# A change to a kernel

A Trainium2 kernel in raw Bass for eight cores. Each change is traced through the code before it is run; then its result is given, and at the end why.

## The inputs

From the reference program:

~~~python
kernel_name = 'mk_decoder_postln_d1_seqx_r8_95b9ea'
~~~

The reference program's inputs, by name, type and shape, before any split over the cores:

~~~text
x: float32 [16, 56, 256]
ctx_2048: float32 [16, 1500, 256]
mask_BxS2_ik0: int32 [16, 1500]
L0_attn_Wq: float32 [256, 256]
L0_attn_bq: float32 [256]
L0_attn_Wk: float32 [256, 128]
L0_attn_bk: float32 [128]
L0_attn_Wv: float32 [256, 128]
L0_attn_bv: float32 [128]
L0_attn_Wo: float32 [256, 256]
L0_attn_bo: float32 [256]
L0_attn_Wr: float32 [256, 16]
L0_attn_br: float32 [16]
L0_xattn_Wq: float32 [256, 256]
L0_xattn_bq: float32 [256]
L0_xattn_Wk: float32 [256, 256]
L0_xattn_bk: float32 [256]
L0_xattn_Wv: float32 [256, 256]
L0_xattn_bv: float32 [256]
L0_xattn_Wo: float32 [256, 256]
L0_xattn_bo: float32 [256]
L0_xattn_ln_gamma: float32 [256]
L0_xattn_ln_beta: float32 [256]
L0_xattn_residual_scale: float32 []
L0_ffn_weight_up: float32 [1024, 256]
L0_ffn_weight_down: float32 [256, 1024]
L0_ffn_norm_weight: float32 [256]
L0_ffn_gamma: float32 [256]
~~~

## The kernel

This version passes the check below. Parts that the changes do not touch are left out, as marked.

~~~python
from contextlib import ExitStack
import numpy as np
import concourse.bass as bass
from concourse import mybir
F32 = mybir.dt.float32
F32R = mybir.dt.float32r
BF16 = mybir.dt.bfloat16
I32 = mybir.dt.int32
ALU = mybir.AluOpType
ACT = mybir.ActivationFunctionType
AX = mybir.AxisListType
CORES = 8
BATCH, SEQ, D = 16, 56, 256
B = BATCH // CORES
CTX = 1500
NH, HD = 16, 16
NKV = 8
HID = 1024
SLOT = 64
KD = D // 128
HB = HID // 128
HG = 4
HN = HID // HG
CT = 125
NT = CTX // CT
NCH = 3
CH = CTX // NCH
TPC = NT // NCH
CHUNKS = B * NCH
PIECES = 2 + TPC
PAIR = 2 * SEQ
HQ = 4 * SEQ
CYCLES = B * NT // 2
RING = 4
PR = 4
CR = 3
CS = 4
WP = 4
HC = CH // 2
BEFORE = 17
LATE = (2, 1, 2, 1, 2, 1, 1, 1, 2, 2, 2, 2)
DOWN_MAGNITUDES = (0, 1, 1, 2)
FIRST_LATE = 3
LOWS = {4: 2, 5: 4}
SUMS_AT = 3
TERNARY_AT = (5, 5, 6, 6, 7, 9, 9, 10)
FINISH_AT = (7, 8)
LATE_ROWS_AT = 3
GAIN_AT = 8
WARM_FIRST, WARM_OUT, WARM_NORM = 11, 3, 23
SCALE = float(HD) ** -0.5
CLIP = 50.0
EXP_MAX = float(np.exp(np.float64(CLIP)))
EXP_MIN = float(np.exp(np.float64(-CLIP)))
NEG = -1e30
MAGIC = 1.5 * 2.0 ** 23
QB = 127.0
R_BV1, R_BO1 = 384, 512
R_BO2, R_LNG, R_LNB, R_NW, R_FG, R_LATE = 0, 256, 512, 768, 1024, 1280
K_ID, K_DH, K_COS, K_SIN = 0, 128, 144, 160
C_BQ2, C_BK2, C_BV2, C_BR, C_RS = 176, 178, 180, 182, 183
C_HALF, C_BQ2H = 184, 186
K_ALL = 188
L_K, L_V = KD * 32, KD * 32 + K_ALL
L_ALL = L_V + KD * 128
F_QK, F_ALL = KD * 128, KD * 512
H_ALL = KD * D + KD * HC
def spread(ap, axis, n):
    ap = ap.unsqueeze(axis)
    shape = list(ap.shape)
    shape[axis] = n
    return ap.to_broadcast(shape)
def build(nc, x, first, consts, values_0, ctx_0b, w_k, ctx_in, mask, w_o, w_q2, w_o2, w_up, w_down,
          rows_early, rows_late, out):
    with ExitStack() as ctx:
        def sb(name, shape, dt=F32):
            return ctx.enter_context(nc.sbuf_tensor(name, shape, dt))
        def sem(name):
            return ctx.enter_context(nc.semaphore(name))
        SC = ctx.enter_context(nc.psum_tensor("SC", [128, 3, 2, 512], F32))
        A = [ctx.enter_context(nc.psum_tensor(f"A{i}", [128, 512], F32)) for i in range(2)]
        W = [SC[:, 2, i, :] for i in range(2)]
        ring = [W[0], W[1], A[0], A[1]]
        S = [SC[:, i // 2, i % 2, :] for i in range(4)]
# ... lines 85 to 87 left out
        kc = consts_sb[:, L_K:L_V]
        wv1 = consts_sb[:, L_V:L_ALL].rearrange("p (k n) -> p k n", k=KD)
        ident = kc[:, K_ID:K_ID + 128]
        d2 = kc[:, C_HALF:C_HALF + 2]
        dh = kc[0:SLOT, K_DH:K_DH + 16]
        rl = sb("rl", [128, R_LATE])
        sgam, lng_rs = (rl[:, r:r + D] for r in (R_FG, R_LNG))
        ones = sb("ones", [128, 128])
        warm_w = sb("warm_w", [128, 128], BF16)
        half = sb("half", [128, 1])
        neg_half = sb("neg_half", [128, 1])
# ... lines 99 to 107 left out
        wscale = sb("wscale", [128, 2])
        wpos = sb("wpos", [128, 2])
        wneg = sb("wneg", [128, 2])
        nbr = sb("nbr", [128, 1])
        rs = sb("rs", [128, 1])
        rs2 = sb("rs2", [128, 1])
        mski = sb("mski", [CT, B * NT], I32)
        mscale = sb("mscale", [CT, B * NT])
        mbias = sb("mbias", [CT, B * NT])
        x1 = sb("x1", [128, D])
        x1b = sb("x1b", [128, D])
        o2T = sb("o2T", [128, KD, 128])
# ... lines 120 to 124 left out
        with ExitStack() as lent:
            def early(name, shape, dt=F32):
                return lent.enter_context(nc.sbuf_tensor(name, shape, dt))
# ... lines 128 to 154 left out
            st_rec = early("st_rec", [128, NH])
            st_wide = early("st_wide", [128, D])
            recT = early("recT", [128, D])
            stats1 = early("stats1", [128, 6])
            mv1 = early("mv1", [128, 2])
            table = early("table", [128, 1])
            eps1 = early("eps1", [128, 1])
            rstd1 = early("rstd1", [128, 1])
        xTt = first_sb[:, 0:F_QK].rearrange("p (k n) -> p k n", k=KD)
        w1 = first_sb[:, F_QK:F_ALL].rearrange("p (k n) -> p k n", k=KD)
# ... lines 165 to 169 left out
        P = [sb(f"P{i}", [CT, NH * SEQ]) for i in range(PR)]
        swapped = sb("swapped", [128, KD, SEQ])
        rec = sb("rec", [128, KD, SEQ])
        num = sb("num", [128, KD, SEQ])
        num_high = sb("num_high", [128, KD, SEQ])
        small = sb("small", [128, 36])
        stats2, mv2, stats3, mv3, stats4, mv4 = (
            small[:, o:o + n] for o, n in ((0, 6), (6, 2), (8, 6), (14, 2), (16, 6), (22, 2)))
        eps, eps3, rstd, rstd3, root, scale3 = (small[:, 24 + i:25 + i] for i in range(6))
        umax, least, unit, quant, s5 = (small[:, 30 + i:31 + i] for i in range(5))
        rows = craw[:, 0, :, :, :].rearrange("p h k n -> p (h k n)")
        dl, x2 = (rows[:, D * i:D * i + D] for i in range(2))
        rows_2 = craw[:, 1, :, :, :].rearrange("p h k n -> p (h k n)")
        xn, ffn, y3 = (rows_2[:, D * i:D * i + D] for i in range(3))
# ... lines 184 to 197 left out
        wq2_in = sem("wq2_in")
# ... lines 199 to 202 left out
        rl_in = sem("rl_in")
        y_out = sem("y_out")
        set_ones = sem("set_ones")
        set_den = sem("set_den")
        set_warm = sem("set_warm")
        set_cols = sem("set_cols")
        set_zero = sem("set_zero")
# ... lines 210 to 214 left out
        w_sums = sem("w_sums")
        w_means = sem("w_means")
        w_bounds = sem("w_bounds")
        w_below = sem("w_below")
        w_ternary = sem("w_ternary")
        sgam_ready = sem("sgam_ready")
        gain_ready = sem("gain_ready")
# ... lines 222 to 253 left out
        y1_ready = sem("y1_ready")
        y1_stats = sem("y1_stats")
        y1_aggr = sem("y1_aggr")
        y1_eps = sem("y1_eps")
        y1_rstd = sem("y1_rstd")
        y1_normed = sem("y1_normed")
        x1T_ready = sem("x1T_ready")
# ... lines 261 to 277 left out
        num_steps = sem("num_steps")
        o2_ready = sem("o2_ready")
        d3_ready = sem("d3_ready")
        t_steps = sem("t_steps")
        x1b_ready = sem("x1b_ready")
        eps_ready = sem("eps_ready")
        pow_done = sem("pow_done")
        x2_kept = sem("x2_kept")
        s5_ready = sem("s5_ready")
# ... lines 287 to 296 left out
        y3_steps = sem("y3_steps")
        y3_ready = sem("y3_ready")
        VALUES = range(2, PIECES)
        ORDER = [(n, r) for n in range(3) for r in ((*VALUES, 0, 1) if n < 2 else (0, 1, *VALUES))]
        ORDER += [(3, 0), (3, 1), (3, 2), (3, 3), (4, 0), (3, 4), (3, 5), (4, 1), (5, 0), (5, 1),
                  *((n, r) for n in (4, 5) for r in VALUES)]
        BY_VECTOR = len(ORDER) - 2
        RINGS = [i % RING if i < BEFORE else i % 2 for i in range(len(ORDER))]
        def between(c):
            return BEFORE + sum(LATE[:c]), BEFORE + sum(LATE[:c + 1])
        def chunk_in(n):
            return c_in[(n - 1) % CR], 16 * ((n - 1) // CR) + 16
        def high_made(n):
            return (chi_ready, n) if n < FIRST_LATE else (chi_late_ready, n - FIRST_LATE + 1)
        def raw(n):
            return craw[:, (n - 1) % CR, :, :, :]
        def bank_of(i):
            return ring[RINGS[i]]
        def last_piece(ring_bank, end):
            return max((j for j in range(end) if RINGS[j] == ring_bank), default=None)
        def k_count(i):
            return sum(r < 2 for _, r in ORDER[:i + 1])
        def v_count(i):
            return sum(r >= 2 for _, r in ORDER[:i + 1])
        def hT_group(part, g):
            n = HB // HG
            return hT[part][:, n * g:n * g + n, :].rearrange("p k n -> p (k n)")
        def steps_at(c, cycles):
            return [step for step, cycle in enumerate(cycles) if cycle == c]
        def ternary_part(i, part):
            n = KD * HID // WP
            return (up_raw, down_raw)[i], slice(n * part, n * part + n)
        def at(n, r):
            return ORDER.index((n, r))
        def chunk_end(n):
            return max(at(n, r) for r in range(PIECES)) + 1
        block = ctx.enter_context(nc.Block())
        @block.sync
        def _(sp):
            def chunk(n):
                if n > CR:
                    sp.wait_ge(clo_ready, n - CR)
                sp.dma_start(raw(n), ctx_in[n - 1, :, :, :, :]).then_inc(c_in[(n - 1) % CR], 16)
            sp.dma_start(first_sb[:, :], first).then_inc(first_in, 16)
            sp.dma_start(consts_sb[:, :], consts).then_inc(consts_in, 16)
            sp.dma_start(half0[:, :], values_0).then_inc(half_in[0], 16)
            sp.dma_start(half1[:, :, :], ctx_0b).then_inc(half_in[1], 16)
            sp.dma_start(wk_raw[:, :], w_k).then_inc(wk_in, 16)
            chunk(1)
            chunk(2)
            sp.dma_start(wo[:, :, :], w_o).then_inc(wo_in, 16)
            sp.dma_start(xt[:, :], x).then_inc(x_in, 16)
            sp.dma_start(re[:, :], rows_early[R_BO1:R_BO1 + D].partition_broadcast(128)).then_inc(re_in, 16)
            chunk(3)
            sp.dma_start(wq2[:, :, :], w_q2).then_inc(wq2_in, 16)
            sp.dma_start(mski[:, :], mask).then_inc(mask_in, 16)
            sp.dma_start(up_raw[:, :], w_up).then_inc(up_in, 16)
            sp.dma_start(down_raw[:, :], w_down).then_inc(down_in, 16)
            chunk(4)
            sp.dma_start(rl[:, :], rows_late.partition_broadcast(128)).then_inc(rl_in, 16)
            sp.dma_start(wo2[:, :, :], w_o2).then_inc(wo2_in, 16)
            chunk(5)
            sp.wait_ge(y3_ready, 1)
            sp.dma_start(out[0, :, :], y3[0:SEQ, :]).then_inc(y_out, 16)
            sp.wait_ge(y_out, 16 * B)
        @block.tensor
        def _(te):
            def queries_keys():
                te.wait_ge(first_in, 16)
                for k in range(KD):
                    te.matmul(S[2][:, 0:384], xTt[:, k, :], w1[:, k, :], start=k == 0, stop=False)
                te.wait_ge(set_ones, 1)
                te.wait_ge(brow_in, 16)
                te.matmul(S[2][:, 0:384], ones[0:1, :], brow[0:1, 0:384], start=False, stop=True).then_inc(qk_ready, 1)
            def route():
                te.wait_ge(consts_in, 16)
                for b in range(B):
                    for k in range(KD):
                        mm = te.matmul(A[0][32 * b:32 * b + 32, 0:SLOT], w1r[:, k, :],
                                       xTt[:, k, SLOT * b:SLOT * b + SLOT], start=k == 0, stop=k == KD - 1)
                mm.then_inc(route_ready, 1)
            def turn_queries_keys():
                te.wait_ge(roped, 1)
                for j in range(2):
                    mm = te.transpose(S[0][:, 128 * j:128 * j + 128], qkr[:, 128 * j:128 * j + 128], ident)
                mm.then_inc(qT_ready, 1)
                te.transpose(S[1][:, 0:128], qkr[:, 256:384], ident).then_inc(kT_ready, 1)
            def self_scores():
                te.wait_ge(qT_copied, 1)
                te.wait_ge(kbd_ready, 1)
                for j in range(2):
                    for b in range(B):
                        for rg in range(4):
                            rows_g = slice(32 * rg, 32 * rg + 32)
                            mm = te.matmul(S[rg][SLOT * b:SLOT * b + SLOT, PAIR * j:PAIR * j + PAIR],
                                           qT[rows_g, j, SLOT * b:SLOT * b + SLOT], kbd[rows_g, b, :, :],
                                           start=j == 0, stop=False)
                mm.then_inc(s1_dots, 1)
# ... lines 395 to 408 left out
            def self_values():
                for b in range(B):
                    for k in range(KD + 1):
                        for j in range(2):
                            o = A[1][SLOT * j:SLOT * j + SLOT, 128 * b:128 * b + 128]
                            if k < KD:
                                te.matmul(o, xTt[:, k, SLOT * b:SLOT * b + SLOT], wv1[:, k, :], start=k == 0, stop=False)
                            else:
                                mm = te.matmul(o, ones[0:1, 0:SLOT], brow[0:1, R_BV1:R_BO1], start=False, stop=True)
                mm.then_inc(v1_ready, 1)
            def turn_exponentials():
                te.wait_ge(s1_sub, 2)
                te.wait_ge(p1_exp, 2)
                for g in range(NKV):
                    mm = te.transpose(S[g // 4][:, 128 * (g % 4):128 * (g % 4) + 128],
                                      pe[:, 128 * g:128 * g + 128], ident)
                    if g % 4 == 3:
                        mm.then_inc(pT_ready, 1)
            def self_products():
                te.wait_ge(pTa_copied, 1)
                te.wait_ge(pTb_copied, 1)
                for g in range(NKV):
                    for b in range(B):
                        c = 128 * (g // 4) + SLOT * b
                        mm = te.matmul(S[0][32 * (g % 4):32 * (g % 4) + 32, c:c + SLOT], vbd[:, b, g, :],
                                       pT[:, g, SLOT * b:SLOT * b + SLOT], start=True, stop=True)
                mm.then_inc(oT_ready, 1)
            def turn_reciprocals():
                te.wait_ge(p1_wide, 1)
                for h in range(2):
                    mm = te.matmul(S[2][:, 128 * h:128 * h + 128], st_wide[:, 128 * h:128 * h + 128], ident, start=True, stop=True)
                mm.then_inc(recT_ready, 1)
            def self_project():
                te.wait_ge(wo_in, 16)
                te.wait_ge(oT_copied, 1)
                for k in range(KD):
                    mm = te.matmul(S[1][:, 0:D], oT[:, k, :], wo[:, k, :], start=k == 0, stop=k == KD - 1)
                mm.then_inc(o1_ready, 1)
            def turn_rows():
                te.wait_ge(y1_normed, 1)
                for j in range(KD):
                    mm = te.transpose(S[2][:, 128 * j:128 * j + 128], x1[:, 128 * j:128 * j + 128], ident)
                mm.then_inc(x1T_ready, 1)
            def cross_queries():
                te.wait_ge(wq2_in, 16)
                te.wait_ge(x1T_copied, 1)
                for j in range(KD):
                    for k in range(KD):
                        mm = te.matmul(S[3 - 3 * j][:, 0:128], wq2[:, k, 128 * j:128 * j + 128],
                                       x1T[:, k, :], start=k == 0, stop=k == KD - 1)
                    mm.then_inc(q2_ready, 1)
            products = ((0, 0), (1, 0), (0, 1))
            def bank_free(ring_bank, end=len(ORDER)):
                before = last_piece(ring_bank, end)
                if before is not None:
                    if ORDER[before][1] < 2:
                        te.wait_ge(k_ready, k_count(before))
                    else:
                        te.wait_ge(v_ready, v_count(before))
# ... lines 468 to 501 left out
            def parts(first, last, steps):
                for s in steps:
                    for i in range(first, last):
                        product(i, s)
            def pieces(first, last):
                for i in range(first, last):
                    parts(i, i + 1, range(3))
# ... lines 509 to 548 left out
                                           start=i == 0 and k == e == 0, stop=i == NT - 1 and k == e == 1)
                mm.then_inc(pv_done, 1)
            def out_bias():
                te.wait_ge(rl_in, 16)
                te.wait_ge(wo2_in, 16)
                te.wait_ge(num_steps, 2)
                te.matmul(A[0][:, 0:D], ones[0:1, :], rl[0:1, R_BO2:R_BO2 + D], start=True, stop=False)
                for k in range(KD):
                    te.matmul(A[0][:, 0:D], spread(kc[:, C_BV2 + k], 1, 128), wo2[:, k, :], start=False, stop=False)
            def out_project():
                te.wait_ge(num_steps, 3)
                for k in range(KD):
                    te.wait_ge(o2_ready, k + 1)
                    mm = te.matmul(A[0][:, 0:D], o2T[:, k, :], wo2[:, k, :], start=False, stop=k == KD - 1)
                mm.then_inc(d3_ready, 1)
            def keep_warm(bank, n):
                for _ in range(n):
                    te.matmul(bank[:, 0:512], warm_w[:, :], spread(warm_w[:, :], 1, 4), start=True, stop=True)
# ... lines 567 to 623 left out
            def turn(g):
                te.wait_ge(h_ready, g + 1)
                for k in range(HN // 128):
                    mm = te.transpose(turned[g][:, 128 * k:128 * k + 128], th[:, HN * g + 128 * k:HN * g + 128 * k + 128],
                                      ident)
                mm.then_inc(hT_ready, 1)
            def down(g, part):
                te.wait_ge((hThi_ready, hTlo_ready)[part], g + 1)
                for k in range(HB // HG * g, HB // HG * (g + 1)):
                    mm = te.matmul(W[1][:, 0:D], hT[part][:, k, :], wdn[:, k, :],
                                   start=part == 0 and k == 0, stop=part == 1 and k == HB - 1)
                return mm
# ... lines 636 to 645 left out
        def _(se):
            def split_weights(i):
                hi, r = ((wv[0], wv_raw), (wk[0], wk_raw[:, :]))[i]
                se.wait_ge((half_in[0], wk_in)[i], 16)
                se.copy(hi[:, :, :].rearrange("p k n -> p (k n)"), r).then_inc(whi_ready, 1)
            def self_values(j):
                rows_j = slice(SLOT * j, SLOT * j + SLOT)
                se.wait_ge(set_zero, 4)
                se.wait_ge(v1_ready, 1)
                se.copy(vbd[rows_j, :, :, HD * j:HD * j + HD].rearrange("p b g d -> p (b g) d"),
                        A[1][rows_j, 0:D].rearrange("p (h d) -> p h d", d=HD)).then_inc(vbd_ready, 1)
            def take_piece(i):
                n, r = ORDER[i]
                b, c = divmod(n, NCH)
                bank = bank_of(i)
                se.wait_ge(piece_ready, i + 1)
                if r < 2:
                    se.activation(kst[b][:, r, CH * c:CH * c + CH], bank[:, 0:CH], ACT.Identity,
                                  bias=kc[:, C_BK2 + r:C_BK2 + r + 1]).then_inc(k_ready, 1)
                else:
                    se.copy(v2[b][0:CT, TPC * c + r - 2, :, 0:4:3, :],
                            bank[0:CT, 0:D].rearrange("p (g e d) -> p g e d", e=2, d=HD)).then_inc(v_ready, 1)
            def take_pieces(first, last):
                for i in range(first, last):
                    take_piece(i)
            def split_high(n):
                arrived, count = chunk_in(n)
                se.wait_ge(arrived, count)
                se.copy(chi[:, n % CS, :, :, :], raw(n)).then_inc(chi_ready, 1)
            def magnitudes(part):
                n = KD * HID // WP
                cols = slice(n * part, n * part + n)
                se.wait_ge(up_in, 16)
                se.activation(wup[:, :, :].rearrange("p k n -> p (k n)")[:, cols], up_raw[:, cols], ACT.Abs,
                              accum_out=wsum[:, 0, part:part + 1]).then_inc(w_abs, 1)
            def self_exponentials(j):
                se.wait_ge(s1_sub, j + 1)
                se.activation(pe4[:, :, j, :], pe4[:, :, j, :], ACT.Exp, scale=SCALE).then_inc(p1_exp, 1)
            def exponentials(t):
                se.wait_ge(s2_ready, t // 2 + 1)
                if t >= PR:
                    se.wait_ge(pv_done, t - PR + 1)
                n = HQ * (t % 2)
                o = P[t % PR][:, :].rearrange("p (g n) -> p g n", g=4)
                for q0, q1 in ((0, PAIR), (PAIR, HQ)) if t == B * NT - 1 else ((0, HQ),):
                    se.activation(o[:, :, q0:q1], S4[0:CT, :, n + q0:n + q1], ACT.Exp, bias=mbias[:, t:t + 1],
                                  scale=mscale[:, t:t + 1]).then_inc(p2_exp, 1)
# ... lines 693 to 729 left out
            for e in range(2):
                se.activation(qbd[:, :, 1, e, :], src, ACT.Identity, bias=kc[:, C_BQ2H + e:C_BQ2H + e + 1],
                              scale=kc[:, C_HALF + e:C_HALF + e + 1]).then_inc(qbd_ready[1], 1)
            take_pieces(15, 16)
            magnitudes(3)
# ... lines 735 to 741 left out
            se.wait_ge(den_steps, 6)
            se.wait_ge(num_steps, 3)
            for e, o in enumerate((num, num_high)):
                se.activation(o[:, :, :], blocks[:, e], ACT.Identity, scale=kc[:, C_HALF + e:C_HALF + e + 1])\
                  .then_inc(num_steps, 1)
            se.wait_ge(xqT_ready, 1)
            se.activation(xqT[:, 0, :], W[0][:, 0:128], ACT.Identity, bias=neg_magic[:, :]).then_inc(xqT_copied[0], 1)
            se.wait_ge(s5_ready, 1)
            for g in range(HG):
                se.wait_ge(up_ready, g + 1)
                se.activation(th[:, HN * g:HN * g + HN], S[g][:, 0:HN], ACT.Tanh, scale=s5).then_inc(tanh_ready, 1)
            for g in range(HG):
                se.wait_ge(hT_ready, g + 1)
                se.copy(hT_group(0, g), turned[g][:, 0:HN]).then_inc(hThi_ready, 1)
            se.wait_ge(y3_ready, 1)
            se.dma_start(out[1, :, :], y3[SLOT:SLOT + SEQ, :]).then_inc(y_out, 16)
        @block.gpsimd
        def _(ge):
            ge.memset(ones[:, :], 1.0).then_inc(set_ones, 1)
            ge.memset(neg_half[:, :], -0.5).then_inc(set_ones, 1)
            ge.memset(neg_magic[:, :], -MAGIC).then_inc(set_ones, 1)
            ge.memset(half[:, :], 0.5).then_inc(set_ones, 1)
            for b in range(B):
                ge.memset(v2[b][:, :, :, 1:3, :], 1.0).then_inc(set_den, 1)
            def weights_low(i):
                hi, lo, r = ((wv[0], wv[1], wv_raw), (wk[0], wk[1], wk_raw[:, :]))[i]
                ge.wait_ge(whi_ready, i + 1)
                ge.tensor_tensor(lo[:, :, :].rearrange("p k n -> p (k n)"), r,
                                 hi[:, :, :].rearrange("p k n -> p (k n)").bitcast(F32), ALU.subtract)\
                  .then_inc(wlo_ready, 1)
            ge.wait_ge(consts_in, 16)
            ge.tensor_copy(sel[:, :, :], spread(dh, 2, SLOT)).then_inc(sel_ready, 1)
            ge.wait_ge(half_in[0], 16)
            ge.tensor_copy(chi[:, 0, 0, :, :], c0_raw[0]).then_inc(chi0_ready[0], 1)
            weights_low(0)
            ge.wait_ge(chi0_ready[1], 1)
            ge.tensor_tensor(clo[:, 0, 1, :, :], c0_raw[1], chi[:, 0, 1, :, :].bitcast(F32), ALU.subtract)\
              .then_inc(clo0_ready[1], 1)
            weights_low(1)
            ge.wait_ge(x_in, 16)
            ge.wait_ge(re_in, 16)
            ge.wait_ge(s1_sub, 2)
            ge.tensor_tensor(xb[:, :], xt[:, :], re[:, :], ALU.add).then_inc(xb_ready, 1)
            ge.wait_ge(set_ones, 2)
            ge.wait_ge(y1_eps, 1)
            ge.tensor_tensor(rstd1[:, :], eps1[:, :], neg_half[:, :], ALU.pow).then_inc(y1_rstd, 1)
            def late_high(n):
                arrived, count = chunk_in(n)
                ge.wait_ge(arrived, count)
                if n >= CS:
                    ge.wait_ge(piece_ready, chunk_end(n - CS))
                ge.tensor_copy(chi[:, n % CS, :, :, :], raw(n)).then_inc(chi_late_ready, 1)
            ge.wait_ge(y1_normed, 1)
            for n in range(FIRST_LATE, CHUNKS):
                late_high(n)
            for o, of, power, s in ((rstd, eps, neg_half, 1), (root, eps, half, 2), (scale3, eps, neg_half, 2),
                                    (rstd3, eps3, neg_half, 3), (rstd, eps, neg_half, 4)):
                ge.wait_ge(eps_ready, s)
                ge.tensor_tensor(o, of, power[:, :], ALU.pow).then_inc(pow_done, 1)
        @block.vector
        def _(ve):
            heads = "p (h d) -> p h d"
            def split_low(n):
                ve.wait_ge(*high_made(n))
                if n >= CS:
                    ve.wait_ge(piece_ready, chunk_end(n - CS))
                ve.tensor_tensor(clo[:, n % CS, :, :, :], raw(n),
                                 chi[:, n % CS, :, :, :].bitcast(F32), ALU.subtract).then_inc(clo_ready, 1)
            def down_magnitudes(part):
                ve.wait_ge(down_in, 16)
                _, cols = ternary_part(1, part)
                ve.tensor_reduce(wsum[:, 1, part:part + 1], down_raw[:, cols], AX.X, ALU.add,
                                 apply_absolute_value=True).then_inc(w_abs, 1)
            sig = [0]
            def sig_step(ins):
                sig[0] += 1
                ins.then_inc(sig_steps, 1)
            def sig_wait():
                ve.wait_ge(sig_steps, sig[0])
            def route(part):
# ... lines 822 to 832 left out
                else:
                    sig_wait()
                    ve.tensor_scalar(negm[:, :], sg[2][:, 0:SEQ], 0.0, NEG, ALU.is_ge, ALU.mult).then_inc(negm_ready, 1)
            def ternary(step):
                i, part = divmod(step, WP)
                r, cols = ternary_part(i, part)
                o = (wup, wdn)[i][:, :, :].rearrange("p k n -> p (k n)")[:, cols]
                below = o if i == 0 else o.bitcast(F32)
                if step == 0:
                    ve.wait_ge(w_bounds, 2)
                ve.tensor_scalar(o, r[:, cols], wneg[:, i:i + 1], None, ALU.is_lt).then_inc(w_below, 1)
                ve.wait_ge(w_below, step + 1)
                ve.scalar_tensor_tensor(o, r[:, cols], wpos[:, i:i + 1], below, ALU.is_gt, ALU.subtract)\
                  .then_inc(w_ternary, 1)
            def queries():
                src = S[3][:, 0:128].rearrange("p (b q) -> p b q", b=B)[:, :, 0:SEQ]
                ve.wait_ge(q2_ready, 1)
                for e in range(2):
                    ve.tensor_scalar(qbd[:, :, 0, e, :], src, kc[:, C_BQ2:C_BQ2 + 1], kc[:, C_HALF + e:C_HALF + e + 1],
                                     ALU.add, ALU.mult).then_inc(qbd_ready[0], 1)
# ... lines 853 to 857 left out
            ve.wait_ge(consts_in, 16)
            ve.tensor_scalar(nbr[:, :], kc[:, C_BR:C_BR + 1], -1.0, None, ALU.mult).then_inc(set_cols, 1)
            ve.wait_ge(qk_ready, 1)
            q3 = S[2][:, 0:384].rearrange(heads, d=HD)
# ... lines 862 to 868 left out
            ve.wait_ge(rope_sin, 2)
            ve.tensor_tensor(qkr[:, :], qkr[:, :], rcos[:, :], ALU.add).then_inc(roped, 1)
            route(0)
            ve.wait_ge(kT_ready, 1)
# ... lines 873 to 881 left out
            for j in range(2):
# ... lines 883 to 887 left out
                ve.tensor_tensor(pe4[:, :, j, :].rearrange("p (r e) k -> p r e k", e=2), s3, spread(top, 3, SEQ),
                                 ALU.subtract).then_inc(s1_sub, 1)
            split_low(1)
            ve.wait_ge(p1_exp, 2)
            ve.tensor_reduce(st_sum[:, :], pe3, AX.X, ALU.add).then_inc(p1_sum, 1)
            ve.wait_ge(p1_sum, 1)
            ve.reciprocal(st_rec[:, :], st_sum[:, :]).then_inc(p1_rec, 1)
# ... lines 895 to 901 left out
            ve.wait_ge(xb_ready, 1)
            ve.tensor_tensor(y1, S[1][:, 0:D], xb[:, :], ALU.add).then_inc(y1_ready, 1)
            ve.wait_ge(y1_ready, 1)
            ve.bn_stats(stats1[:, :], y1).then_inc(y1_stats, 1)
            ve.wait_ge(y1_stats, 1)
            ve.bn_aggr(mv1[:, :], stats1[:, :]).then_inc(y1_aggr, 1)
            ve.wait_ge(y1_aggr, 1)
            ve.tensor_scalar(eps1[:, :], mv1[:, 1:2], 1e-5, None, ALU.add).then_inc(y1_eps, 1)
            ve.wait_ge(mask_in, 16)
            ve.tensor_scalar(mbias[:, :], mski[:, :], 0.5, None, ALU.is_gt).then_inc(set_mask, 1)
            ve.wait_ge(set_mask, 1)
            ve.tensor_scalar(mscale[:, :], mbias[:, :], SCALE, None, ALU.mult).then_inc(mask_read, 1)
            ve.wait_ge(y1_rstd, 1)
            ve.tensor_scalar(x1[:, :], y1, mv1[:, 0:1], rstd1[:, :], ALU.subtract, ALU.mult).then_inc(y1_normed, 1)
            ve.wait_ge(mask_read, 1)
            ve.tensor_scalar(mbias[:, :], mbias[:, :], CLIP, -CLIP, ALU.mult, ALU.add).then_inc(set_mask, 1)
            ve.tensor_scalar(rs[:, :], kc[:, C_RS:C_RS + 1], 0.0, 0.3, ALU.max, ALU.min).then_inc(set_cols, 1)
            queries()
            split_low(3)
            def late_rows():
                ve.wait_ge(rl_in, 16)
                ve.wait_ge(set_cols, 2)
                ve.tensor_scalar(lng_rs, lng_rs, rs[:, :], None, ALU.mult).then_inc(gain_ready, 1)
                ve.tensor_tensor(rs2[:, :], rs[:, :], rs[:, :], ALU.mult).then_inc(gain_ready, 1)
                ve.wait_ge(y1_normed, 1)
                ve.tensor_tensor(x1b[:, :], x1[:, :], rl[:, R_LNB:R_LNB + D], ALU.add).then_inc(x1b_ready, 1)
            def finish(b, part):
                blocks = A[b][:, 0:2 * PAIR].rearrange("p (k e q) -> p e k q", k=KD, e=2)
                low, high = (kc[:, C_HALF + e:C_HALF + e + 1] for e in range(2))
                if part == 0:
                    ve.wait_ge(pv_done, NT * (b + 1))
                    ve.tensor_scalar(swapped[:, :, :], blocks[:, 1], low, None, ALU.mult).then_inc(den_steps, 1)
                    ve.wait_ge(den_steps, 4 * b + 1)
                    ve.scalar_tensor_tensor(swapped[:, :, :], blocks[:, 0], high, swapped[:, :, :],
                                            ALU.mult, ALU.add).then_inc(den_steps, 1)
                    ve.wait_ge(den_steps, 4 * b + 2)
                    ve.stream_shuffle(rec[:, :, :], swapped[:, :, :], [(i + HD) % 32 for i in range(32)])\
                      .then_inc(den_steps, 1)
                    ve.tensor_scalar(num[:, :, :], blocks[:, 0], low, None, ALU.mult).then_inc(num_steps, 1)
                else:
                    ve.wait_ge(den_steps, 4 * b + 3)
                    ve.reciprocal(rec[:, :, :], rec[:, :, :]).then_inc(den_steps, 1)
                    ve.wait_ge(num_steps, 3 * b + 1)
                    ve.scalar_tensor_tensor(num[:, :, :], blocks[:, 1], high, num[:, :, :], ALU.mult, ALU.add)\
                      .then_inc(num_steps, 1)
                    ve.wait_ge(den_steps, 4 * b + 4)
                    ve.wait_ge(num_steps, 3 * b + 2)
                    ve.tensor_tensor(o2T[:, :, SLOT * b:SLOT * b + SEQ], num[:, :, :], rec[:, :, :], ALU.mult)\
                      .then_inc(num_steps, 1)
            def take_last(i):
                n, r = ORDER[i]
                b, c = divmod(n, NCH)
                ve.wait_ge(piece_ready, i + 1)
                ve.tensor_copy(v2[b][0:CT, TPC * c + r - 2, :, 0:4:3, :],
                               bank_of(i)[0:CT, 0:D].rearrange("p (g e d) -> p g e d", e=2, d=HD)).then_inc(v_last_ready, 1)
            for c in range(CYCLES):
# ... lines 958 to 970 left out
                if c == SUMS_AT + 1:
# ... lines 972 to 977 left out
                    ve.wait_ge(w_means, 2)
                    ve.tensor_scalar(wpos[:, :], wscale[:, :], 0.5, None, ALU.mult).then_inc(w_bounds, 1)
                    ve.tensor_scalar(wneg[:, :], wscale[:, :], -0.5, None, ALU.mult).then_inc(w_bounds, 1)
                if c == LATE_ROWS_AT:
                    late_rows()
                if c == GAIN_AT:
                    ve.tensor_scalar(sgam, sgam, wscale[:, 1:2], None, ALU.mult)\
# ... lines 985 to 991 left out
            ve.wait_ge(pv_done, B * NT)
            ve.tensor_scalar(swapped[:, :, :], blocks[:, 1], low, None, ALU.mult).then_inc(den_steps, 1)
            ve.wait_ge(den_steps, 5)
            ve.scalar_tensor_tensor(swapped[:, :, :], blocks[:, 0], high, swapped[:, :, :], ALU.mult, ALU.add)\
              .then_inc(den_steps, 1)
            ve.wait_ge(den_steps, 6)
            ve.stream_shuffle(rec[:, :, :], swapped[:, :, :], [(i + HD) % 32 for i in range(32)]).then_inc(den_steps, 1)
            ve.wait_ge(den_steps, 7)
            ve.reciprocal(rec[:, 0, :], rec[:, 0, :]).then_inc(den_steps, 1)
            ve.wait_ge(num_steps, 5)
            ve.tensor_tensor(num[:, :, :], num[:, :, :], num_high[:, :, :], ALU.add).then_inc(num_steps, 1)
            ve.wait_ge(den_steps, 8)
            ve.wait_ge(num_steps, 6)
            ve.tensor_tensor(o2T[:, 0, SLOT:SLOT + SEQ], num[:, 0, :], rec[:, 0, :], ALU.mult).then_inc(o2_ready, 1)
            ve.reciprocal(rec[:, 1, :], rec[:, 1, :]).then_inc(den_steps, 1)
            ve.wait_ge(den_steps, 9)
            ve.tensor_tensor(o2T[:, 1, SLOT:SLOT + SEQ], num[:, 1, :], rec[:, 1, :], ALU.mult).then_inc(o2_ready, 1)
            steps = [0]
            def step(ins):
                steps[0] += 1
                ins.then_inc(t_steps, 1)
            def wait_steps():
                ve.wait_ge(t_steps, steps[0])
            ve.wait_ge(gain_ready, 2)
            ve.wait_ge(x1b_ready, 1)
            ve.wait_ge(d3_ready, 1)
            step(ve.bn_stats(stats2, A[0][:, 0:D]))
            wait_steps()
            step(ve.bn_aggr(mv2, stats2))
            wait_steps()
            ve.tensor_scalar(eps, mv2[:, 1:2], rs2[:, :], 1e-5, ALU.mult, ALU.add).then_inc(eps_ready, 1)
            step(ve.scalar_tensor_tensor(dl, A[0][:, 0:D], mv2[:, 0:1], lng_rs, ALU.subtract, ALU.mult))
            wait_steps()
            ve.wait_ge(pow_done, 1)
            step(ve.scalar_tensor_tensor(x2, dl, rstd, x1b[:, :], ALU.mult, ALU.add))
            wait_steps()
            step(ve.bn_stats(stats3, x2))
            wait_steps()
            step(ve.bn_aggr(mv3, stats3))
            wait_steps()
            mean, var = mv3[:, 0:1], mv3[:, 1:2]
            ve.tensor_scalar(eps, var, 1.0 + 1e-6, 1e-11, ALU.mult, ALU.add).then_inc(eps_ready, 1)
            step(ve.scalar_tensor_tensor(xn, x2, mean, rl[:, R_NW:R_NW + D], ALU.subtract, ALU.mult))
            ve.tensor_scalar(eps3, var, 1e-5, None, ALU.add).then_inc(eps_ready, 1)
            wait_steps()
            step(ve.tensor_reduce(umax, xn, AX.X, ALU.max, apply_absolute_value=True))
            ve.wait_ge(pow_done, 2)
            step(ve.tensor_scalar(least, root, 1e-8, None, ALU.mult))
            wait_steps()
            step(ve.tensor_scalar(unit, umax, least, 1.0 / QB, ALU.max, ALU.mult))
            wait_steps()
            step(ve.reciprocal(quant, unit))
            wait_steps()
            ve.tensor_scalar(xn, xn, quant, MAGIC, ALU.mult, ALU.add).then_inc(xq_ready, 1)
            ve.wait_ge(sgam_ready, 1)
            ve.wait_ge(w_bounds, 2)
            ve.wait_ge(pow_done, 3)
            ve.tensor_scalar(s5, unit, scale3, wpos[:, 0:1], ALU.mult, ALU.mult).then_inc(s5_ready, 1)
            ve.wait_ge(xqT_ready, 2)
            ve.tensor_scalar(xqT[:, 1, :], W[1][:, 0:128], -MAGIC, None, ALU.add).then_inc(xqT_copied[1], 1)
            ve.wait_ge(pow_done, 4)
            ve.tensor_scalar(x2, x2, mean, rstd3, ALU.subtract, ALU.mult).then_inc(x2_kept, 1)
            for g in range(HG):
                ve.wait_ge(tanh_ready, g + 1)
                units = th[:, HN * g:HN * g + HN]
                ve.scalar_tensor_tensor(units, units, 1.0, S[g][:, 0:HN], ALU.add, ALU.mult).then_inc(h_ready, 1)
            for g in range(HG):
                ve.wait_ge(hThi_ready, g + 1)
                ve.tensor_tensor(hT_group(1, g), turned[g][:, 0:HN], hT_group(0, g).bitcast(F32), ALU.subtract)\
                  .then_inc(hTlo_ready, 1)
            ve.wait_ge(s5_ready, 1)
            ve.wait_ge(x2_kept, 1)
            ve.wait_ge(dn_ready, 1)
            ve.scalar_tensor_tensor(ffn, W[1][:, 0:D], s5, sgam, ALU.mult, ALU.mult).then_inc(y3_steps, 1)
            ve.wait_ge(y3_steps, 1)
            ve.scalar_tensor_tensor(y3, x2, 2.0, ffn, ALU.mult, ALU.add).then_inc(y3_steps, 1)
            ve.wait_ge(y3_steps, 2)
            ve.bn_stats(stats4, y3).then_inc(y3_steps, 1)
            ve.wait_ge(y3_steps, 3)
            ve.bn_aggr(mv4, stats4).then_inc(y3_steps, 1)
            ve.wait_ge(y3_steps, 4)
            ve.tensor_scalar(eps, mv4[:, 1:2], 1e-5, None, ALU.add).then_inc(eps_ready, 1)
            ve.wait_ge(pow_done, 5)
            ve.tensor_scalar(y3, y3, mv4[:, 0:1], rstd, ALU.subtract, ALU.mult).then_inc(y3_ready, 1)
def kernel(**inputs):
    import concourse.bacc as bacc
    from concourse.bass_utils import run_bass_kernel_spmd
    a = {k: np.asarray(v) for k, v in inputs.items()}
    def by_partition(w):
        return w.reshape(-1, 128, w.shape[1]).transpose(1, 0, 2)
    def flat(w):
        return by_partition(w).reshape(128, -1)
# ... lines 1084 to 1093 left out
    for b in range(B):
        r = slice(SLOT * b, SLOT * b + SEQ)
        consts[r, K_COS:K_COS + HD] = np.tile(np.cos(freqs), 2)
# ... lines 1097 to 1128 left out
    for core in range(CORES):
# ... lines 1130 to 1136 left out
    args = [nc.dram_tensor(f"in_{k}", feeds[0][f"in_{k}"].shape, mybir.dt.from_np(feeds[0][f"in_{k}"].dtype),
                           kind="ExternalInput").ap() for k in names]
    out = nc.dram_tensor("out", (B, SEQ, D), F32, kind="ExternalOutput").ap()
# ... lines 1140 to 1143 left out
~~~

## The check

Each version is built for the chip and then run in the instruction-level simulator with its race detector on. The run must end, and the outputs must be finite and agree with the reference within bounds. A version can fail by a data race, a semaphore race, a deadlock, NaN or inf, wrong values, a read of memory that it has not written, or a refusal by the build. The simulator fills memory that was never written with NaN and refuses most reads of bytes that still belong to an earlier tile.

## Change 1, to the kernel above

~~~diff
--- before.py
+++ after.py
@@ -55,6 +55,7 @@
 NEG = -1e30
 MAGIC = 1.5 * 2.0 ** 23
 QB = 127.0
+LEAST = 1e-8
 R_BV1, R_BO1 = 384, 512
 R_BO2, R_LNG, R_LNB, R_NW, R_FG, R_LATE = 0, 256, 512, 768, 1024, 1280
 K_ID, K_DH, K_COS, K_SIN = 0, 128, 144, 160
@@ -91,7 +92,7 @@
         d2 = kc[:, C_HALF:C_HALF + 2]
         dh = kc[0:SLOT, K_DH:K_DH + 16]
         rl = sb("rl", [128, R_LATE])
-        sgam, lng_rs = (rl[:, r:r + D] for r in (R_FG, R_LNG))
+        sgam, lng, bo2 = (rl[:, r:r + D] for r in (R_FG, R_LNG, R_BO2))
         ones = sb("ones", [128, 128])
         warm_w = sb("warm_w", [128, 128], BF16)
         half = sb("half", [128, 1])
@@ -108,9 +109,10 @@
         wscale = sb("wscale", [128, 2])
         wpos = sb("wpos", [128, 2])
         wneg = sb("wneg", [128, 2])
+        whalf = sb("whalf", [128, 1])
         nbr = sb("nbr", [128, 1])
         rs = sb("rs", [128, 1])
-        rs2 = sb("rs2", [128, 1])
+        stats = sb("stats", [128, 3, 9])
         mski = sb("mski", [CT, B * NT], I32)
         mscale = sb("mscale", [CT, B * NT])
         mbias = sb("mbias", [CT, B * NT])
@@ -155,10 +157,8 @@
             st_rec = early("st_rec", [128, NH])
             st_wide = early("st_wide", [128, D])
             recT = early("recT", [128, D])
-            stats1 = early("stats1", [128, 6])
             mv1 = early("mv1", [128, 2])
             table = early("table", [128, 1])
-            eps1 = early("eps1", [128, 1])
             rstd1 = early("rstd1", [128, 1])
         xTt = first_sb[:, 0:F_QK].rearrange("p (k n) -> p k n", k=KD)
         w1 = first_sb[:, F_QK:F_ALL].rearrange("p (k n) -> p k n", k=KD)
@@ -172,11 +172,10 @@
         rec = sb("rec", [128, KD, SEQ])
         num = sb("num", [128, KD, SEQ])
         num_high = sb("num_high", [128, KD, SEQ])
-        small = sb("small", [128, 36])
-        stats2, mv2, stats3, mv3, stats4, mv4 = (
-            small[:, o:o + n] for o, n in ((0, 6), (6, 2), (8, 6), (14, 2), (16, 6), (22, 2)))
-        eps, eps3, rstd, rstd3, root, scale3 = (small[:, 24 + i:25 + i] for i in range(6))
-        umax, least, unit, quant, s5 = (small[:, 30 + i:31 + i] for i in range(5))
+        small = sb("small", [128, 22])
+        stats3, mv2, mv3, mv4 = (small[:, o:o + n] for o, n in ((0, 6), (6, 2), (8, 2), (10, 2)))
+        stats1, stats2, stats4 = (stats[:, i, :] for i in range(3))
+        eps, eps3, rstd, rstd3, least, scale3, umax, unit, quant, s5 = (small[:, 12 + i:13 + i] for i in range(10))
         rows = craw[:, 0, :, :, :].rearrange("p h k n -> p (h k n)")
         dl, x2 = (rows[:, D * i:D * i + D] for i in range(2))
         rows_2 = craw[:, 1, :, :, :].rearrange("p h k n -> p (h k n)")
@@ -203,6 +202,7 @@
         rl_in = sem("rl_in")
         y_out = sem("y_out")
         set_ones = sem("set_ones")
+        set_eps = sem("set_eps")
         set_den = sem("set_den")
         set_warm = sem("set_warm")
         set_cols = sem("set_cols")
@@ -215,6 +215,7 @@
         w_sums = sem("w_sums")
         w_means = sem("w_means")
         w_bounds = sem("w_bounds")
+        w_half = sem("w_half")
         w_below = sem("w_below")
         w_ternary = sem("w_ternary")
         sgam_ready = sem("sgam_ready")
@@ -254,7 +255,6 @@
         y1_ready = sem("y1_ready")
         y1_stats = sem("y1_stats")
         y1_aggr = sem("y1_aggr")
-        y1_eps = sem("y1_eps")
         y1_rstd = sem("y1_rstd")
         y1_normed = sem("y1_normed")
         x1T_ready = sem("x1T_ready")
@@ -279,6 +279,8 @@
         o2_ready = sem("o2_ready")
         d3_ready = sem("d3_ready")
         t_steps = sem("t_steps")
+        d3_aggr = sem("d3_aggr")
+        x2_aggr = sem("x2_aggr")
         x1b_ready = sem("x1b_ready")
         eps_ready = sem("eps_ready")
         pow_done = sem("pow_done")
@@ -549,10 +551,10 @@
                                            start=i == 0 and k == e == 0, stop=i == NT - 1 and k == e == 1)
                 mm.then_inc(pv_done, 1)
             def out_bias():
-                te.wait_ge(rl_in, 16)
+                te.wait_ge(gain_ready, 2)
                 te.wait_ge(wo2_in, 16)
                 te.wait_ge(num_steps, 2)
-                te.matmul(A[0][:, 0:D], ones[0:1, :], rl[0:1, R_BO2:R_BO2 + D], start=True, stop=False)
+                te.matmul(A[0][:, 0:D], ones[0:1, :], bo2[0:1, :], start=True, stop=False)
                 for k in range(KD):
                     te.matmul(A[0][:, 0:D], spread(kc[:, C_BV2 + k], 1, 128), wo2[:, k, :], start=False, stop=False)
             def out_project():
@@ -761,6 +763,8 @@
             ge.memset(neg_half[:, :], -0.5).then_inc(set_ones, 1)
             ge.memset(neg_magic[:, :], -MAGIC).then_inc(set_ones, 1)
             ge.memset(half[:, :], 0.5).then_inc(set_ones, 1)
+            ge.memset(stats[:, :, 6:8], 0.0).then_inc(set_eps, 1)
+            ge.memset(stats[:, :, 8:9], D * 1e-5).then_inc(set_eps, 1)
             for b in range(B):
                 ge.memset(v2[b][:, :, :, 1:3, :], 1.0).then_inc(set_den, 1)
             def weights_low(i):
@@ -782,9 +786,8 @@
             ge.wait_ge(re_in, 16)
             ge.wait_ge(s1_sub, 2)
             ge.tensor_tensor(xb[:, :], xt[:, :], re[:, :], ALU.add).then_inc(xb_ready, 1)
-            ge.wait_ge(set_ones, 2)
-            ge.wait_ge(y1_eps, 1)
-            ge.tensor_tensor(rstd1[:, :], eps1[:, :], neg_half[:, :], ALU.pow).then_inc(y1_rstd, 1)
+            ge.wait_ge(y1_aggr, 1)
+            ge.tensor_tensor(rstd1[:, :], mv1[:, 1:2], neg_half[:, :], ALU.pow).then_inc(y1_rstd, 1)
             def late_high(n):
                 arrived, count = chunk_in(n)
                 ge.wait_ge(arrived, count)
@@ -794,10 +797,15 @@
             ge.wait_ge(y1_normed, 1)
             for n in range(FIRST_LATE, CHUNKS):
                 late_high(n)
-            for o, of, power, s in ((rstd, eps, neg_half, 1), (root, eps, half, 2), (scale3, eps, neg_half, 2),
-                                    (rstd3, eps3, neg_half, 3), (rstd, eps, neg_half, 4)):
-                ge.wait_ge(eps_ready, s)
-                ge.tensor_tensor(o, of, power[:, :], ALU.pow).then_inc(pow_done, 1)
+            ge.wait_ge(d3_aggr, 1)
+            ge.tensor_tensor(rstd, mv2[:, 1:2], neg_half[:, :], ALU.pow).then_inc(pow_done, 1)
+            ge.wait_ge(eps_ready, 1)
+            ge.tensor_tensor(least, eps, half[:, :], ALU.pow).then_inc(pow_done, 1)
+            ge.tensor_tensor(scale3, eps, neg_half[:, :], ALU.pow).then_inc(pow_done, 1)
+            ge.wait_ge(eps_ready, 2)
+            ge.tensor_tensor(rstd3, eps3, neg_half[:, :], ALU.pow).then_inc(pow_done, 1)
+            ge.wait_ge(y3_steps, 4)
+            ge.tensor_tensor(rstd, mv4[:, 1:2], neg_half[:, :], ALU.pow).then_inc(pow_done, 1)
         @block.vector
         def _(ve):
             heads = "p (h d) -> p h d"
@@ -902,11 +910,10 @@
             ve.wait_ge(xb_ready, 1)
             ve.tensor_tensor(y1, S[1][:, 0:D], xb[:, :], ALU.add).then_inc(y1_ready, 1)
             ve.wait_ge(y1_ready, 1)
-            ve.bn_stats(stats1[:, :], y1).then_inc(y1_stats, 1)
+            ve.bn_stats(stats1[:, 0:6], y1).then_inc(y1_stats, 1)
+            ve.wait_ge(set_eps, 2)
             ve.wait_ge(y1_stats, 1)
             ve.bn_aggr(mv1[:, :], stats1[:, :]).then_inc(y1_aggr, 1)
-            ve.wait_ge(y1_aggr, 1)
-            ve.tensor_scalar(eps1[:, :], mv1[:, 1:2], 1e-5, None, ALU.add).then_inc(y1_eps, 1)
             ve.wait_ge(mask_in, 16)
             ve.tensor_scalar(mbias[:, :], mski[:, :], 0.5, None, ALU.is_gt).then_inc(set_mask, 1)
             ve.wait_ge(set_mask, 1)
@@ -921,8 +928,9 @@
             def late_rows():
                 ve.wait_ge(rl_in, 16)
                 ve.wait_ge(set_cols, 2)
-                ve.tensor_scalar(lng_rs, lng_rs, rs[:, :], None, ALU.mult).then_inc(gain_ready, 1)
-                ve.tensor_tensor(rs2[:, :], rs[:, :], rs[:, :], ALU.mult).then_inc(gain_ready, 1)
+                ve.tensor_scalar(bo2, bo2, rs[:, :], None, ALU.mult).then_inc(gain_ready, 1)
+                ve.tensor_scalar(kc[:, C_BV2:C_BV2 + KD], kc[:, C_BV2:C_BV2 + KD], rs[:, :], None, ALU.mult)\
+                  .then_inc(gain_ready, 1)
                 ve.wait_ge(y1_normed, 1)
                 ve.tensor_tensor(x1b[:, :], x1[:, :], rl[:, R_LNB:R_LNB + D], ALU.add).then_inc(x1b_ready, 1)
             def finish(b, part):
@@ -946,8 +954,8 @@
                       .then_inc(num_steps, 1)
                     ve.wait_ge(den_steps, 4 * b + 4)
                     ve.wait_ge(num_steps, 3 * b + 2)
-                    ve.tensor_tensor(o2T[:, :, SLOT * b:SLOT * b + SEQ], num[:, :, :], rec[:, :, :], ALU.mult)\
-                      .then_inc(num_steps, 1)
+                    ve.scalar_tensor_tensor(o2T[:, :, SLOT * b:SLOT * b + SEQ], num[:, :, :], rs[:, :], rec[:, :, :],
+                                            ALU.mult, ALU.mult).then_inc(num_steps, 1)
             def take_last(i):
                 n, r = ORDER[i]
                 b, c = divmod(n, NCH)
@@ -978,6 +986,7 @@
                     ve.wait_ge(w_means, 2)
                     ve.tensor_scalar(wpos[:, :], wscale[:, :], 0.5, None, ALU.mult).then_inc(w_bounds, 1)
                     ve.tensor_scalar(wneg[:, :], wscale[:, :], -0.5, None, ALU.mult).then_inc(w_bounds, 1)
+                    ve.tensor_scalar(whalf[:, :], wscale[:, 0:1], 0.5 * LEAST, None, ALU.mult).then_inc(w_half, 1)
                 if c == LATE_ROWS_AT:
                     late_rows()
                 if c == GAIN_AT:
@@ -1002,41 +1011,41 @@
             ve.tensor_tensor(num[:, :, :], num[:, :, :], num_high[:, :, :], ALU.add).then_inc(num_steps, 1)
             ve.wait_ge(den_steps, 8)
             ve.wait_ge(num_steps, 6)
-            ve.tensor_tensor(o2T[:, 0, SLOT:SLOT + SEQ], num[:, 0, :], rec[:, 0, :], ALU.mult).then_inc(o2_ready, 1)
+            ve.scalar_tensor_tensor(o2T[:, 0, SLOT:SLOT + SEQ], num[:, 0, :], rs[:, :], rec[:, 0, :], ALU.mult, ALU.mult)\
+              .then_inc(o2_ready, 1)
             ve.reciprocal(rec[:, 1, :], rec[:, 1, :]).then_inc(den_steps, 1)
             ve.wait_ge(den_steps, 9)
-            ve.tensor_tensor(o2T[:, 1, SLOT:SLOT + SEQ], num[:, 1, :], rec[:, 1, :], ALU.mult).then_inc(o2_ready, 1)
+            ve.scalar_tensor_tensor(o2T[:, 1, SLOT:SLOT + SEQ], num[:, 1, :], rs[:, :], rec[:, 1, :], ALU.mult, ALU.mult)\
+              .then_inc(o2_ready, 1)
             steps = [0]
             def step(ins):
                 steps[0] += 1
                 ins.then_inc(t_steps, 1)
             def wait_steps():
                 ve.wait_ge(t_steps, steps[0])
-            ve.wait_ge(gain_ready, 2)
             ve.wait_ge(x1b_ready, 1)
             ve.wait_ge(d3_ready, 1)
-            step(ve.bn_stats(stats2, A[0][:, 0:D]))
+            step(ve.bn_stats(stats2[:, 0:6], A[0][:, 0:D]))
             wait_steps()
-            step(ve.bn_aggr(mv2, stats2))
-            wait_steps()
-            ve.tensor_scalar(eps, mv2[:, 1:2], rs2[:, :], 1e-5, ALU.mult, ALU.add).then_inc(eps_ready, 1)
-            step(ve.scalar_tensor_tensor(dl, A[0][:, 0:D], mv2[:, 0:1], lng_rs, ALU.subtract, ALU.mult))
+            ve.bn_aggr(mv2, stats2).then_inc(d3_aggr, 1)
+            ve.wait_ge(d3_aggr, 1)
+            step(ve.scalar_tensor_tensor(dl, A[0][:, 0:D], mv2[:, 0:1], lng, ALU.subtract, ALU.mult))
             wait_steps()
             ve.wait_ge(pow_done, 1)
             step(ve.scalar_tensor_tensor(x2, dl, rstd, x1b[:, :], ALU.mult, ALU.add))
             wait_steps()
             step(ve.bn_stats(stats3, x2))
             wait_steps()
-            step(ve.bn_aggr(mv3, stats3))
-            wait_steps()
+            ve.bn_aggr(mv3, stats3).then_inc(x2_aggr, 1)
+            ve.wait_ge(x2_aggr, 1)
             mean, var = mv3[:, 0:1], mv3[:, 1:2]
-            ve.tensor_scalar(eps, var, 1.0 + 1e-6, 1e-11, ALU.mult, ALU.add).then_inc(eps_ready, 1)
+            ve.tensor_scalar(eps, var, LEAST * LEAST * (1.0 + 1e-6), LEAST * LEAST * 1e-11, ALU.mult, ALU.add)\
+              .then_inc(eps_ready, 1)
             step(ve.scalar_tensor_tensor(xn, x2, mean, rl[:, R_NW:R_NW + D], ALU.subtract, ALU.mult))
             ve.tensor_scalar(eps3, var, 1e-5, None, ALU.add).then_inc(eps_ready, 1)
             wait_steps()
             step(ve.tensor_reduce(umax, xn, AX.X, ALU.max, apply_absolute_value=True))
             ve.wait_ge(pow_done, 2)
-            step(ve.tensor_scalar(least, root, 1e-8, None, ALU.mult))
             wait_steps()
             step(ve.tensor_scalar(unit, umax, least, 1.0 / QB, ALU.max, ALU.mult))
             wait_steps()
@@ -1044,9 +1053,9 @@
             wait_steps()
             ve.tensor_scalar(xn, xn, quant, MAGIC, ALU.mult, ALU.add).then_inc(xq_ready, 1)
             ve.wait_ge(sgam_ready, 1)
-            ve.wait_ge(w_bounds, 2)
+            ve.wait_ge(w_half, 1)
             ve.wait_ge(pow_done, 3)
-            ve.tensor_scalar(s5, unit, scale3, wpos[:, 0:1], ALU.mult, ALU.mult).then_inc(s5_ready, 1)
+            ve.tensor_scalar(s5, unit, scale3, whalf[:, :], ALU.mult, ALU.mult).then_inc(s5_ready, 1)
             ve.wait_ge(xqT_ready, 2)
             ve.tensor_scalar(xqT[:, 1, :], W[1][:, 0:128], -MAGIC, None, ALU.add).then_inc(xqT_copied[1], 1)
             ve.wait_ge(pow_done, 4)
@@ -1066,11 +1075,10 @@
             ve.wait_ge(y3_steps, 1)
             ve.scalar_tensor_tensor(y3, x2, 2.0, ffn, ALU.mult, ALU.add).then_inc(y3_steps, 1)
             ve.wait_ge(y3_steps, 2)
-            ve.bn_stats(stats4, y3).then_inc(y3_steps, 1)
+            ve.bn_stats(stats4[:, 0:6], y3).then_inc(y3_steps, 1)
             ve.wait_ge(y3_steps, 3)
             ve.bn_aggr(mv4, stats4).then_inc(y3_steps, 1)
             ve.wait_ge(y3_steps, 4)
-            ve.tensor_scalar(eps, mv4[:, 1:2], 1e-5, None, ALU.add).then_inc(eps_ready, 1)
             ve.wait_ge(pow_done, 5)
             ve.tensor_scalar(y3, y3, mv4[:, 0:1], rstd, ALU.subtract, ALU.mult).then_inc(y3_ready, 1)
 def kernel(**inputs):
~~~

### Trace

1. The diff in order.
- `LEAST = 1e-8` is added.
- `lng_rs` becomes `lng`; `bo2` names `rl[:, 0:256]`.
- `whalf` [128,1] is added; `rs2` gives way to `stats` [128,3,9]; the early `stats1` and `eps1` go.
- `small` shrinks from 36 to 22 columns and is cut anew.
- Semaphores `set_eps`, `w_half`, `d3_aggr`, `x2_aggr` are added; `y1_eps` goes.
- `out_bias` waits on `gain_ready` 2 instead of `rl_in`, and reads `bo2`.
- gpsimd gets two memsets into `stats`. The `set_ones` 2 wait goes, and the powers read `mv1`, `mv2`, `mv4` directly.
- The first `bn_aggr` reads 9 columns.
- `late_rows` scales `bo2` and `kc[:, 180:182]` by `rs`.
- The three `o2T` writes multiply by `rs`.
- The tail drops the eps adds on `mv2` and `mv4` and the `least` step; `s5` uses `whalf`.

2. Cutting of `small`: `stats3` 0:6, `mv2` 6:8, `mv3` 8:10, `mv4` 10:12, then ten single columns from `12 + i`, so 12 to 21. The width 22 holds exactly. Ten names meet ten slices. `stats1, stats2, stats4` are rows 0, 1, 2 of `stats`, each [128,9].

3. Space: `stats` is 108 bytes, `whalf` 4, against 4 for `rs2` and 56 given back by `small`; about 52 bytes of growth before padding, with 28 early bytes freed. Does the early shift put `mv1` or `rstd1` under a buffer that is written too soon? Their last read is the `x1` operation that increments `y1_normed`. `P` is written only after cross scores, which need `x1T` and therefore `y1_normed`; `swapped`, `rec`, `num` and `small` are written later still. `stats` itself is allocated before `lent`, so its early memsets do not land in lent bytes.

4. The third statistics group. `ge.memset(stats[:, :, 6:8], 0.0)` and `ge.memset(stats[:, :, 8:9], D * 1e-5)` give count 0, mean 0, sum of squares 0.00256, if the six values of `bn_stats` are two triples of count, mean and count times variance. Merged with 256 elements, the mean is unchanged and the variance gains 0.00256 / 256 = 1e-5, the removed eps. Is a nine-column input legal, and does a zero count divide? The Trainium skill does not say. A merge that weights by count and divides by the total has divisor 256, so it stays finite; a merge that divides each group by its own count would give NaN. This stays as a residual risk.

5. Who writes those nine columns before each aggregate? For `stats1`: columns 0:6 by `bn_stats` with `y1_stats` 1 waited, columns 6:9 by gpsimd with `ve.wait_ge(set_eps, 2)`. Exactly two increments exist, so 2 means both. The same two memsets cover rows 1 and 2. `stats2` waits through `wait_steps()`, `stats4` through `y3_steps` 3. Both follow the `set_eps` wait on the same queue.

6. The removed `ge.wait_ge(set_ones, 2)`. Is `neg_half` read by gpsimd without an order against its memset? The Trainium skill's GPSIMD page warns about consecutive Pool instructions when a core reads partitions another core wrote. Both operands here cover partitions 0 to 127 in [128,1] form, so each core reads its own 16. There is also a chain: the `stats` memsets stand after the `neg_half` memset on the Pool queue, vector waits `set_eps` 2, then increments `y1_aggr`, on which gpsimd waits. Each core finishes its share of `neg_half` before its share of the `stats` memsets. The same chain stands behind `half`.

7. `y1_eps` removal: `y1_rstd` comes from `mv1[:, 1:2]` after `y1_aggr` 1. The `x1` operation waits `y1_rstd` 1, which implies `mv1` is complete. Its direct `y1_aggr` wait on vector is gone, but the path vector to gpsimd to vector replaces it.

8. Algebra of `rs`. Formerly the unscaled projection y gave (y − mean)·lng·rs / sqrt(rs²·var + 1e-5). Now bias, value bias and `o2T` are all scaled, so the bank holds rs·y, its aggregate is rs²·var + 1e-5, and `dl` times `rstd` matches. All three contributions in A[0] are scaled: `bo2`, `kc` columns 180 and 181, and `o2T` for b = 0 (`finish`) and for both k of b = 1. Formerly `rs` was applied per token partition and now per feature partition, so it must be one value on every partition. The host lines filling `C_RS` are left out. Its clamp and use as one residual scale fit a scalar.

9. Is `kc[:, 180:182]` read by others? Identity is 0:128, `C_BK2` is 178:180, `C_BR` 182, `C_RS` 183, halves 184 on. Only `out_bias` reads `C_BV2` in the printed lines. Vector waited `consts_in` 16 first. `gain_ready` takes one increment from each scaling, and TensorE waits for 2, after vector's own `rl_in` wait. So the dropped `rl_in` is covered.

10. Could that new wait deadlock? `late_rows` runs at cycle 3; `num_steps` 2, already demanded by `out_bias`, comes from `finish` at cycles 7 and 8. The new condition is met earlier on the same vector queue. `rs` itself is complete for `finish`: `late_rows` waits `set_cols` 2. `x1b_ready` and reads of `lng` follow the vector's `rl_in` wait, so dropping `gain_ready` from vector costs nothing.

11. Power counts. pow_done: `rstd` 1, `least` 2, `scale3` 3, `rstd3` 4, `rstd` 5, as the consumers expect. eps_ready: `eps` 1, `eps3` 2, matching the gpsimd waits. The fifth power overwrites `rstd` after `y3_steps` 4; its old reader, the `x2` step, was waited for long before. `t_steps` loses three increments, but `steps[0]` counts only `step` calls, so waits stay consistent. `d3_aggr` and `x2_aggr` are waited on by vector itself right after each aggregate.

12. Values: `eps` = 1e-16·(var·(1+1e-6) + 1e-11), for var near 1 about 1e-16, with a floor near 1e-27, all normal fp32. Its root is 1e-8 times the old root, the old `least`. `scale3` is 1e8 times the old one, and `whalf` = wscale·0.5·1e-8 cancels it in `s5`. `whalf` is read after `w_half` 1, written after `w_means` 2.

13. Operands: the new `scalar_tensor_tensor` calls start at partition 0 with a [128,1] pointer, `num` and `rec` in SBUF, so no quadrant mismatch arises.

14. Weighing: no race, count fault or value fault follows from the printed lines. The riskiest new access is the nine-column `bn_aggr`; its bytes are closed by `ve.wait_ge(set_eps, 2)`, while acceptance of a zero-count triple rests on the instruction's merge. The forecast is a pass, with a build refusal or NaN there, or a non-uniform `C_RS`, as the remaining doubts.

Verdict before the run: it passes the check (chance of passing: 80 in 100).

### Result

The version passed the check. It also gave the right result on a Trainium2 chip.

## Why change 1 passed

A near version failed with a data race:

~~~text
RaceCondition: Single-core race (core 0)
WRITE(wq2) without proper synchronization with prior op WRITE(small) which is Pool instruction #9, but this WRITE is only synchronized with Pool instructions through #4. The current op is SDMA packets on HWDGE queue of SP (qSPDynamicHW) engines 0,1,2,3,4,5,6,7,8,9,10,11,12,13,14,15 (#11 on engine 0).
Prior Instruction I-1505 :  PL Memset out=[dt.float32@small_set+6:[[51, 128], [9, 3], [1, 2]]] mode=Const constant=0  update:S[set_eps]++1
[cut]
~~~

From that version to this one:

~~~diff
--- before.py
+++ after.py
@@ -113,4 +113,5 @@
         nbr = sb("nbr", [128, 1])
         rs = sb("rs", [128, 1])
+        stats = sb("stats", [128, 3, 9])
         mski = sb("mski", [CT, B * NT], I32)
         mscale = sb("mscale", [CT, B * NT])
@@ -157,4 +158,5 @@
             st_wide = early("st_wide", [128, D])
             recT = early("recT", [128, D])
+            mv1 = early("mv1", [128, 2])
             table = early("table", [128, 1])
             rstd1 = early("rstd1", [128, 1])
@@ -171,9 +173,8 @@
         num = sb("num", [128, KD, SEQ])
         num_high = sb("num_high", [128, KD, SEQ])
-        small = sb("small", [128, 51])
-        stats1, stats2, stats4, stats3, mv1, mv2, mv3, mv4 = (
-            small[:, o:o + n] for o, n in ((0, 9), (9, 9), (18, 9), (27, 6), (33, 2), (35, 2), (37, 2), (39, 2)))
-        stats_eps = small[:, 0:27].rearrange("p (s n) -> p s n", n=9)[:, :, 6:9]
-        eps, eps3, rstd, rstd3, least, scale3, umax, unit, quant, s5 = (small[:, 41 + i:42 + i] for i in range(10))
+        small = sb("small", [128, 22])
+        stats3, mv2, mv3, mv4 = (small[:, o:o + n] for o, n in ((0, 6), (6, 2), (8, 2), (10, 2)))
+        stats1, stats2, stats4 = (stats[:, i, :] for i in range(3))
+        eps, eps3, rstd, rstd3, least, scale3, umax, unit, quant, s5 = (small[:, 12 + i:13 + i] for i in range(10))
         rows = craw[:, 0, :, :, :].rearrange("p h k n -> p (h k n)")
         dl, x2 = (rows[:, D * i:D * i + D] for i in range(2))
@@ -763,6 +764,6 @@
             ge.memset(neg_magic[:, :], -MAGIC).then_inc(set_ones, 1)
             ge.memset(half[:, :], 0.5).then_inc(set_ones, 1)
-            ge.memset(stats_eps[:, :, 0:2], 0.0).then_inc(set_eps, 1)
-            ge.memset(stats_eps[:, :, 2:3], D * 1e-5).then_inc(set_eps, 1)
+            ge.memset(stats[:, :, 6:8], 0.0).then_inc(set_eps, 1)
+            ge.memset(stats[:, :, 8:9], D * 1e-5).then_inc(set_eps, 1)
             for b in range(B):
                 ge.memset(v2[b][:, :, :, 1:3, :], 1.0).then_inc(set_den, 1)
~~~

The easiest place to break was the memory under the two early Pool memsets. In this version they write `stats[:, :, 6:8]` and `stats[:, :, 8:9]`, and `stats = sb("stats", [128, 3, 9])` stands before `with ExitStack() as lent:`. Its bytes are therefore never lent to an early buffer, and no load into a lent or reused place can meet them.

In the near version the nine-column groups were slices of `small = sb("small", [128, 51])`, allocated after the early buffers. The message names a write of `wq2` by an SP-queue DMA against the Pool memset at `small_set+6`, pattern 9 by 3 and 1 by 2, which is `stats_eps[:, :, 0:2]`. So `small` and `wq2` met in the same bytes. `small` is allocated after the lending scope, so it can take bytes that an early buffer used; that `wq2` is such an early buffer is inferred, since its allocation is left out. The DMA was ordered only behind Pool instruction 4, while the memset is Pool instruction 9.

Moving the three groups to `stats` leaves `small` with values first written in the cross-attention tail, long after the `wq2` load. `mv1`, written before then, goes back to `early`. That early memsets must not land in reusable bytes where nothing orders them against the other uses comes from the message and the code.

The trace in hindsight. The forecast was right. Step 3 decided it: `stats` is allocated before `lent`, so its early memsets miss the lent bytes, which is exactly what the near version got wrong. Its byte counts recount: 108 + 4 against 4 + 56 is 52, and 28 early bytes freed (24 + 4). Its "Their last read is the `x1` operation" holds for `mv1` and `rstd1` in the printed lines. Steps 5, 6, 9 and 11 recount as well.



The result settles the doors left open in steps 4 and 8: the nine-column `bn_aggr` with a zero-count group builds, stays finite and gives the right values in the simulator and on the chip, and `C_RS` acts as one value. Those two rested on an unstated instruction rule and on left-out host lines.

To carry over. When a change adds an early write to a buffer, check where that buffer is allocated relative to a closed lending scope: a buffer placed after it can share bytes with early tensors or loads that nothing orders against the new write.
